# A change to a kernel

A Trainium2 kernel in Tile. Each change is traced through the code before it is run; then its result is given, and at the end why.

## The reference

~~~python
import numpy as np
import jax
import jax.numpy as jnp
def _softmax(x, axis=-1):
    return jax.nn.softmax(x, axis=axis)
def _gelu(x):
    return jax.nn.gelu(x, approximate=True)
def _silu(x):
    return jax.nn.silu(x)
def _sigmoid(x):
    return jax.nn.sigmoid(x)
def _layernorm(x, axis=-1, eps=1e-05):
    m = jnp.mean(x, axis=axis, keepdims=True)
    v = jnp.var(x, axis=axis, keepdims=True)
    return (x - m) / jnp.sqrt(v + eps)
def _scatter_add(tgt, idx, src, axis=0):
    return tgt.at[idx].add(src)
def _segment_sum(src, seg, n):
    return jax.ops.segment_sum(src, seg, n)
kernel_name = 'mk_macaron_d1_jaxref_r8_2745a8'
def setup_inputs(seed: int=0):
    np.random.seed(seed)
    _w = jnp.asarray
    def _L0_attn_setup():
        import jax, jax.numpy as jnp
        import numpy as np
        import math
        HIDDEN = 256
        NUM_HEADS = 16
        HEAD_SIZE = HIDDEN // NUM_HEADS
        BATCH = 2
        SEQ = 256
        key = jax.random.key(seed)
        k_x, k_wq, k_bq, k_wo, k_bo = jax.random.split(key, 5)
        scale_in = 1.0 / math.sqrt(HIDDEN)
        return {'x': jax.random.normal(k_x, (BATCH, SEQ, HIDDEN), dtype=jnp.float32), 'Wqkv': jax.random.normal(k_wq, (HIDDEN, 3 * HIDDEN), dtype=jnp.float32) * scale_in, 'bqkv': jax.random.normal(k_bq, (3 * HIDDEN,), dtype=jnp.float32) * 0.01, 'Wo': jax.random.normal(k_wo, (HIDDEN, HIDDEN), dtype=jnp.float32) * scale_in, 'bo': jax.random.normal(k_bo, (HIDDEN,), dtype=jnp.float32) * 0.01}
    _L0_attn_in = _L0_attn_setup()
    def _L0_ffn_setup():
        import jax, jax.numpy as jnp
        import numpy as np
        HIDDEN = 256
        N_EXPERTS = 8
        N_SHARED = 2
        TOP_K = 2
        MOE_FF = 176
        SHARED_FF = N_SHARED * MOE_FF
        SCALE = 2.5
        BATCH, SEQ = (2, 128)
        key = jax.random.key(seed)
        ks = jax.random.split(key, 8)
        s = 0.02
        return {'hidden_states': jax.random.normal(ks[0], (BATCH, SEQ, HIDDEN), jnp.float32), 'gate_w': jax.random.normal(ks[1], (N_EXPERTS, HIDDEN), jnp.float32) * s, 'shared_wg': jax.random.normal(ks[2], (SHARED_FF, HIDDEN), jnp.float32) * s, 'shared_wu': jax.random.normal(ks[3], (SHARED_FF, HIDDEN), jnp.float32) * s, 'shared_wd': jax.random.normal(ks[4], (HIDDEN, SHARED_FF), jnp.float32) * s, 'exp_wg': jax.random.normal(ks[5], (N_EXPERTS, MOE_FF, HIDDEN), jnp.float32) * s, 'exp_wu': jax.random.normal(ks[6], (N_EXPERTS, MOE_FF, HIDDEN), jnp.float32) * s, 'exp_wd': jax.random.normal(ks[7], (N_EXPERTS, HIDDEN, MOE_FF), jnp.float32) * s}
    _L0_ffn_in = _L0_ffn_setup()
    _d = {'L0_attn_x': _L0_attn_in['x'], 'L0_attn_Wqkv': _L0_attn_in['Wqkv'], 'L0_attn_bqkv': _L0_attn_in['bqkv'], 'L0_attn_Wo': _L0_attn_in['Wo'], 'L0_attn_bo': _L0_attn_in['bo'], 'L0_ffn_gate_w': _L0_ffn_in['gate_w'], 'L0_ffn_shared_wg': _L0_ffn_in['shared_wg'], 'L0_ffn_shared_wu': _L0_ffn_in['shared_wu'], 'L0_ffn_shared_wd': _L0_ffn_in['shared_wd'], 'L0_ffn_exp_wg': _L0_ffn_in['exp_wg'], 'L0_ffn_exp_wu': _L0_ffn_in['exp_wu'], 'L0_ffn_exp_wd': _L0_ffn_in['exp_wd']}
    _x0 = _d['L0_attn_x']
    _d['L0_attn_x'] = jax.random.normal(jax.random.fold_in(jax.random.key(seed), 1), (4, 512, 256), dtype=_x0.dtype)
    del _x0
    return _d
def reference(L0_attn_x, L0_attn_Wqkv, L0_attn_bqkv, L0_attn_Wo, L0_attn_bo, L0_ffn_gate_w, L0_ffn_shared_wg, L0_ffn_shared_wu, L0_ffn_shared_wd, L0_ffn_exp_wg, L0_ffn_exp_wu, L0_ffn_exp_wd):
    def _L0_attn_ref(x, Wqkv, bqkv, Wo, bo):
        import jax, jax.numpy as jnp
        import numpy as np
        import math
        HIDDEN = 256
        NUM_HEADS = 16
        HEAD_SIZE = HIDDEN // NUM_HEADS
        BATCH = 2
        SEQ = 256
        b, s, _ = x.shape
        kqv = x @ Wqkv + bqkv
        kqv = kqv.reshape(b, s, 3, NUM_HEADS, HEAD_SIZE)
        q = kqv[:, :, 0]
        k = kqv[:, :, 1]
        v = kqv[:, :, 2]
        scores = jnp.einsum('bsnh,btnh->bnst', k, q) / math.sqrt(HEAD_SIZE)
        ones = jnp.ones_like(scores)
        scores = jnp.triu(scores) + -10000.0 * jnp.tril(ones, k=-1)
        attn = jax.nn.softmax(scores, axis=2)
        out = jnp.einsum('bnkq,bknh->bqnh', attn, v)
        out = out.reshape(b, s, NUM_HEADS * HEAD_SIZE)
        return out @ Wo + bo
    def _L0_ffn_ref(hidden_states, gate_w, shared_wg, shared_wu, shared_wd, exp_wg, exp_wu, exp_wd):
        import jax, jax.numpy as jnp
        import numpy as np
        HIDDEN = 256
        N_EXPERTS = 8
        N_SHARED = 2
        TOP_K = 2
        MOE_FF = 176
        SHARED_FF = N_SHARED * MOE_FF
        SCALE = 2.5
        BATCH, SEQ = (2, 128)
        B, S, D = hidden_states.shape
        T = B * S
        xf = hidden_states.reshape(T, D)
        scores = jax.nn.sigmoid(xf @ gate_w.T)
        topk_w, topk_idx = jax.lax.top_k(scores, TOP_K)
        topk_w = topk_w / (topk_w.sum(axis=-1, keepdims=True) + 1e-20)
        topk_w = topk_w * SCALE
        shared_out = jax.nn.silu(xf @ shared_wg.T) * (xf @ shared_wu.T) @ shared_wd.T
        h = jax.nn.silu(jnp.einsum('td,efd->etf', xf, exp_wg)) * jnp.einsum('td,efd->etf', xf, exp_wu)
        all_out = jnp.einsum('etf,edf->etd', h, exp_wd)
        picked = all_out[topk_idx, jnp.arange(T)[:, None]]
        routed_out = (topk_w[..., None] * picked).sum(axis=1)
        return (shared_out + routed_out).reshape(B, S, D)
    x = L0_attn_x
    x = x + 0.5 * _L0_ffn_ref(_layernorm(x, axis=-1), L0_ffn_gate_w, L0_ffn_shared_wg, L0_ffn_shared_wu, L0_ffn_shared_wd, L0_ffn_exp_wg, L0_ffn_exp_wu, L0_ffn_exp_wd)
    x = x + _L0_attn_ref(_layernorm(x, axis=-1), L0_attn_Wqkv, L0_attn_bqkv, L0_attn_Wo, L0_attn_bo)
    x = x + 0.5 * _L0_ffn_ref(_layernorm(x, axis=-1), L0_ffn_gate_w, L0_ffn_shared_wg, L0_ffn_shared_wu, L0_ffn_shared_wd, L0_ffn_exp_wg, L0_ffn_exp_wu, L0_ffn_exp_wd)
    return x
_drawn_inputs = setup_inputs
def setup_inputs(seed=0):
    import zlib
    import numpy as np
    out = dict(_drawn_inputs(seed))
    spreads = {}
    factors = {'L0_attn_bqkv': 4.878,
     'L0_attn_bo': 5.872,
     'L0_ffn_gate_w': 8.569,
     'L0_ffn_shared_wg': 2.893,
     'L0_ffn_shared_wu': 2.862,
     'L0_ffn_shared_wd': 2.857,
     'L0_ffn_exp_wg': 2.721,
     'L0_ffn_exp_wu': 2.692,
     'L0_ffn_exp_wd': 2.679}
    for name, (base, spread) in spreads.items():
        noise = np.random.default_rng([zlib.crc32(name.encode()), seed]).standard_normal(out[name].shape)
        drawn = base * np.exp(spread * noise) if base else spread * noise
        out[name] = jnp.asarray(drawn.astype(out[name].dtype))
    for name, factor in factors.items():
        out[name] = (out[name] * factor).astype(out[name].dtype)
    return out
~~~

## The kernel

This version passes the check below. Parts that the changes do not touch are left out, as marked.

~~~python
from contextlib import ExitStack
import concourse.bass as bass
import concourse.tile as tile
from concourse import mybir
from concourse.masks import make_causal_mask, make_identity, make_lower_triangular
from concourse._compat import with_exitstack
F32 = mybir.dt.float32
I32 = mybir.dt.int32
U32 = mybir.dt.uint32
PE = mybir.EngineType.PE
SP = mybir.EngineType.SP
AF = mybir.ActivationFunctionType
ALU = mybir.AluOpType
AX = mybir.AxisListType
PSUM = bass.MemoryType.PSUM
DRAM = bass.MemoryType.DRAM
P = 128
B = 4
S = 512
D = 256
NT = S // P
KD = D // P
H = 16
HD = 16
NG = 4
NH = 2
E = 8
FE = 176
FS = 352
NC = 3
G2 = 2 * FE
FR = FE - P
HP = P // 2
T = B * S
W = D + 16
ROWS = T + P
PADROW = E * ROWS
GROUPS = [range(B), range(B - 1), range(B - 1, B)]
FIRST, MOST, LAST = range(3)
NBS = [len(bs) * S * 2 // P + E - 1 for bs in GROUPS]
NB = max(NBS)
EPS = 1e-5
SCALE = 2.5
MASKED = -10000.0
DROP = -1e30
BIG = 3e38
def rows_of(c):
    return min(P, FS - c * P)
@with_exitstack
def macaron(ctx: ExitStack, tc: tile.TileContext, x_in, wqkv_in, bqkv_in, wo_in, bo_in, gate_in,
            swg_in, swu_in, swd_in, egu_in, ewd_in, out):
    nc = tc.nc
    const = ctx.enter_context(tc.tile_pool(name="const", bufs=1))
    work = ctx.enter_context(tc.tile_pool(name="work", bufs=2))
    dram = ctx.enter_context(tc.tile_pool(name="dram", bufs=1, space=DRAM))
    ps = ctx.enter_context(tc.tile_pool(name="ps", bufs=2, space=PSUM))
    ctx.enter_context(tc.manual_schedule())
    def bank(name, tag, bufs=3):
        return ps.tile([P, S], F32, tag=tag, name=name, bufs=bufs)
    def dense(name):
        return bank(name, "dense", 2)
    xs = [const.tile([P, NT, D], F32, name=f"x{b}") for b in range(B)]
    def load_x(b, eng):
        eng.dma_start(out=xs[b], in_=x_in[b].rearrange("(n p) d -> p n d", p=P))
    gw = const.tile([P, KD, E], F32, name="gw")
    wsg = const.tile([P, KD, FS], F32, name="wsg")
    wsu = const.tile([P, KD, FS], F32, name="wsu")
    wsd = const.tile([P, NC, D], F32, name="wsd")
    wgu = const.tile([P, KD, E * G2], F32, name="wgu")
    wd = const.tile([P, 2, E * D], F32, name="wd")
    wqkv = const.tile([P, KD, 3 * D], F32, name="wqkv")
    wo = const.tile([P, KD, D], F32, name="wo")
    bv = const.tile([P, D], F32, name="bv")
    bo = const.tile([P, D], F32, name="bo")
    bqk = const.tile([P, 2, NH], F32, name="bqk")
# ... lines 76 to 84 left out
    for lo in (0, E * G2 // 2):
# ... lines 86 to 95 left out
    ident = const.tile([P, P], F32, name="ident")
    make_identity(nc, ident)
    power = const.tile([P, NT], F32, name="power")
    nc.vector.memset(power, -0.5)
    desc = const.tile([P, E], F32, name="desc")
    for e in range(E):
        nc.vector.memset(desc[:, e:e + 1], float(E - e))
    triangle = const.tile([P, S], F32, name="triangle")
    nc.gpsimd.memset(triangle, 0.0)
    make_causal_mask(nc, triangle[:, S - P:S], mask_val=DROP)
    later = const.tile([P, P], F32, name="later")
    make_lower_triangular(nc, later, val=1.0, diag=False)
    ones = const.tile([P, P], F32, name="ones")
    nc.gpsimd.memset(ones, 1.0)
    nfloor = const.tile([P, NT], F32, name="nfloor")
# ... lines 111 to 115 left out
    def numbers(pool, name, pattern, base=0, channel=0):
        t = pool.tile([P] + [n for _, n in pattern], F32, name=name)
        nc.gpsimd.iota(t, pattern=pattern, base=base, channel_multiplier=channel,
                       allow_small_or_imprecise_dtypes=True)
        return t
# ... lines 121 to 125 left out
    blank = const.tile([P, W], F32, name="blank")
# ... lines 127 to 130 left out
    ticked = const.tile([1, 1], F32, name="ticked")
    warm = const.tile([P, 1], F32, name="warm")
    nc.scalar.activation(warm, ones[:, 0:1], AF.Exp)
    dispatched, returned = {}, {}
    for g in range(len(GROUPS)):
        dispatched[g] = dram.tile([PADROW + P, W], F32, name=f"dispatched{g}")
        returned[g] = dram.tile([2 * T, D], F32, name=f"returned{g}")
    va = const.tile([P, NT, H, 32], F32, name="va")
    spread = [const.tile([P, NT, 4, 32], F32, name=f"spread{v}") for v in range(2)]
    own = const.tile([P, 2], F32, name="own")
    extra = const.tile([P, 2], F32, name="extra")
    qscale = const.tile([P, 2], F32, name="qscale")
    qbias = const.tile([P, 2, NH], F32, name="qbias")
    kbias = const.tile([P, 2, NH], F32, name="kbias")
    def blanks():
        nc.gpsimd.memset(va, 0.0)
        nc.gpsimd.memset(va[:, :, :, 0:1], 1.0)
        for v in range(2):
            nc.gpsimd.memset(spread[v], 0.0)
    def constants():
        blocks = ident.rearrange("p (r c) -> p r c", c=32)
        for v in range(2):
            nc.vector.tensor_reduce(own[:, v:v + 1], blocks[:, :, 16 * v:16 * v + 16], AX.XY, ALU.add)
            at0 = 16 * (1 - v)
            nc.vector.tensor_reduce(extra[:, v:v + 1], blocks[:, :, at0:at0 + 1], AX.XY, ALU.add)
        nc.vector.tensor_scalar(qscale, extra, -0.25, 0.25, ALU.mult, ALU.add)
        for v in range(2):
            nc.vector.tensor_scalar(qbias[:, v], bqk[:, 0], qscale[:, v:v + 1], None, ALU.mult)
            nc.vector.tensor_scalar(
                kbias[:, v], bqk[:, 1], own[:, v:v + 1], extra[:, v:v + 1], ALU.mult, ALU.add
            )
    stats, roots, shifts, normed = {}, {}, {}, {}
    def measure(b, tiles=range(NT)):
        if tiles[0] == 0:
            stats[b] = work.tile([P, NT, 2], F32, tag="mv", name="mv", bufs=4)
        for t in tiles:
            st = work.tile([P, 6], F32, tag="st", name="st", bufs=4)
            nc.vector.bn_stats(st, xs[b][:, t, :])
            nc.vector.bn_aggr(stats[b][:, t, :], st)
    def root(b):
        rs = work.tile([P, NT], F32, tag="rs", name="rs", bufs=4)
        nc.gpsimd.tensor_scalar(rs, stats[b][:, :, 1], EPS, None, ALU.add)
        nc.gpsimd.tensor_tensor(rs, rs, power, ALU.pow)
        roots[b] = rs
    def offset(b):
        shift = work.tile([P, NT], F32, tag="nmr", name="nmr", bufs=4)
        nc.vector.scalar_tensor_tensor(shift, stats[b][:, :, 0], -1.0, roots[b], ALU.mult, ALU.mult)
        shifts[b] = shift
    def scale(b, tiles=range(NT), pool=None):
        if tiles[0] == 0:
            normed[b] = (pool or work).tile([P, NT, W], F32, tag="xn", name="xn", bufs=4 if pool else 2)
        for t in tiles:
            nc.scalar.activation(
                normed[b][:, t, 0:D], xs[b][:, t, :], AF.Identity,
                bias=shifts[b][:, t:t + 1], scale=roots[b][:, t:t + 1],
            )
    def transposed(src, k, dst):
        pt = dense("pt")
        for t in range(NT):
            nc.tensor.transpose(pt[:, t * P:(t + 1) * P], src[:, t, k * P:(k + 1) * P], ident)
        nc.scalar.copy(dst[:, k, :], pt)
# ... lines 192 to 194 left out
    SYNC = mybir.DependencyInfo(mybir.DependencyClass.Sync, mybir.DependencyReason.DATA)
    def apart(group, members, ins):
        tc.declare_no_dep(ins, group=group, reason="distinct rows")
        tc.add_to_no_dep_group(group, ins)
        members.append(ins)
    def tick():
        nc.gpsimd.memset(ticked, 0.0)
    def after(ins, others):
        for o in others:
            tc.add_manual_dep(ins, o.name, SYNC, reason="rows written through indices")
    def small(tag, shape=(P, NT, E), pool=None):
        if pool:
            return pool.tile(list(shape), F32, tag=f"{tag}w", name=tag)
        return work.tile(list(shape), F32, tag=tag, name=tag)
    def over(v, n):
        return v.unsqueeze(2).to_broadcast([P, n, E])
    def logits(bs, b, half):
        if b == bs[0] and half == 0:
            pl = dense("pl")[:, 0:len(bs) * NT * E]
            tops[bs] = {"pl": pl.rearrange("p (t e) -> p t e", e=E)}
        pl = tops[bs]["pl"]
        for t in (2 * half, 2 * half + 1):
            for k in range(KD):
                nc.tensor.matmul(
                    pl[:, bs.index(b) * NT + t, :],
                    lhsT=rowsT[b][:, k, t * P:(t + 1) * P], rhs=gw[:, k, :],
                    start=(k == 0), stop=(k == KD - 1),
                )
    def sigmoid(bs, i, pool=None):
        r = tops[bs]
        if i == 0:
            r["sc"] = small("r_sc", (P, len(bs) * NT, E), pool)
            nc.vector.tensor_scalar(r["sc"], r["pl"], -80.0, None, ALU.max)
            nc.scalar.activation(r["sc"], r["sc"], AF.Exp, scale=-1.0)
        else:
            nc.vector.tensor_scalar(r["sc"], r["sc"], 1.0, None, ALU.add)
            nc.vector.reciprocal(r["sc"], r["sc"])
    def top(bs, n, pool=None):
        r, nt = tops[bs], len(bs) * NT
        if n == 0:
            r["best"] = small("r_best", (P, 2, nt), pool)
            r["hot"] = small("r_hot", (P, 2, nt, E), pool)
            src = r["sc"]
        else:
            src = small("r_rest", (P, nt, E), pool)
            nc.vector.scalar_tensor_tensor(src, r["hot"][:, 0], -4.0, r["sc"], ALU.mult, ALU.add)
        m = r["best"][:, n]
        nc.vector.tensor_reduce(m, src, AX.X, ALU.max)
        eq = small("r_eq", (P, nt, E), pool)
        nc.vector.tensor_tensor(eq, src, over(m, nt), ALU.is_equal)
        nc.vector.tensor_tensor(eq, eq, desc.unsqueeze(1).to_broadcast([P, nt, E]), ALU.mult)
        km = r[n] = small(f"r_km{n}", (P, nt), pool)
        nc.vector.tensor_reduce(km, eq, AX.X, ALU.max)
        nc.vector.tensor_tensor(r["hot"][:, n], eq, over(km, nt), ALU.is_equal)
        if n == 1:
            r["both"] = small("r_both", (P, nt, E), pool)
            nc.vector.tensor_tensor(r["both"], r["hot"][:, 0], r["hot"][:, 1], ALU.add)
            for i, b in enumerate(bs):
                own = slice(i * NT, (i + 1) * NT)
                tops[b] = {
                    "best": r["best"][:, :, own], "hot": r["hot"][:, :, own],
                    "both": r["both"][:, own], "first": r[0][:, own],
                }
    def count(group, b):
        bs = GROUPS[group]
        if b == bs[0]:
            counts[group] = const.tile([P, len(bs) * NT + 1, E], F32, name=f"counts{group}")
            nc.vector.memset(counts[group][:, 0], 0.0)
        cum = counts[group]
        for t in range(NT):
            n = (b - bs[0]) * NT + t
            nc.vector.tensor_tensor(cum[:, n + 1], cum[:, n], tops[b]["both"][:, t], ALU.add)
    def label(b):
        xn = normed[b]
        nc.gpsimd.memset(xn[:, :, D + 2:W], 0.0)
        nc.gpsimd.tensor_copy(xn[:, :, D], token[:, NT * b:NT * (b + 1)])
        nc.gpsimd.tensor_copy(xn[:, :, D + 1], tops[b]["first"])
    def rank(group, b):
        r = tops[b]
        n = (b - GROUPS[group][0]) * NT
        cum = counts[group][:, n:n + NT]
        pp = dense("pp")[:, 0:NT * E]
        both = r["both"]
        nc.tensor.matmul(pp, lhsT=later, rhs=both.rearrange("p t e -> p (t e)"), start=True, stop=False)
        nc.tensor.matmul(pp, lhsT=ones, rhs=cum.rearrange("p t e -> p (t e)"), start=False, stop=True)
        row = small("r_row")
        nc.vector.tensor_tensor(row, pp.rearrange("p (t e) -> p t e", e=E), first_row, ALU.add)
        sel = small("r_sel", (P, 2, NT, E))
        nc.vector.tensor_tensor(sel, r["hot"], row.unsqueeze(1).to_broadcast([P, 2, NT, E]), ALU.mult)
        dest = small("r_dest", (P, 2, NT))
        nc.vector.tensor_reduce(dest, sel, AX.X, ALU.add)
        at = r["at"] = work.tile([P, 2, NT], U32, tag="r_at", name="r_at")
        nc.vector.tensor_copy(at, dest)
    def gate(group, b):
        best = tops[b]["best"]
        den = small("r_den", (P, NT))
        nc.vector.scalar_tensor_tensor(den, best[:, 0], 1e-20, best[:, 1], ALU.add, ALU.add)
        rec = small("r_rec", (P, NT))
        nc.vector.reciprocal(rec, den)
        g = work.tile([P, 2, NT], F32, tag="gate", name="gate", bufs=B + 1)
        nc.vector.scalar_tensor_tensor(
            g, best, 0.5 * SCALE, rec.unsqueeze(1).to_broadcast([P, 2, NT]), ALU.mult, ALU.mult
        )
        gates[group, b] = g
    def send(group, b, i):
        t, n = i // 2, i % 2
        at = tops[b]["at"]
        tick()
        apart(f"moved{group}", moves[group], nc.gpsimd.indirect_dma_start(
            out=dispatched[group][:], out_offset=bass.IndirectOffsetOnAxis(ap=at[:, n, t:t + 1], axis=0),
            in_=normed[b][:, t, :], in_offset=None,
        ).ins)
    def value(ap, engine, top):
        return nc.values_load(
            ap, engines=[engine], min_val=0, max_val=top,
            skip_runtime_bounds_check_because="the table is made from counts that add up to the tokens",
        )
    tables = {}
    def plan(group, pool=None):
        nb, tiles = NBS[group], len(GROUPS[group]) * NT
        spare, used = None if pool else work.tile([P, S], F32, tag="h", name="spare", bufs=NC + 1), [0]
        def small(name, shape, dt=F32, keep=False):
            if pool or keep:
                return (pool or work).tile(list(shape), dt, tag=f"p_{name}{group}", name=f"p_{name}", bufs=1)
            n = shape[1] * (shape[2] if len(shape) > 2 else 1)
            lo, used[0] = used[0], used[0] + n
            t = spare[:, lo:lo + n]
            return t.rearrange("p (a b) -> p a b", b=shape[2]) if len(shape) > 2 else t
        total = dense("total")[:, 0:E]
        nc.tensor.matmul(total, lhsT=ones, rhs=counts[group][:, tiles], start=True, stop=True)
        apart(f"moved{group}", moves[group], nc.sync.dma_start(
            out=dispatched[group][PADROW:PADROW + P, :], in_=blank
        ).ins)
        pads = small("pads", (P, E), I32, True)
        nc.vector.tensor_tensor(pads, total, first_row[:, 0], ALU.add)
        for e in range(E):
            r = value(pads[0:1, e:e + 1], SP, PADROW - P)
            apart(f"moved{group}", moves[group], nc.sync.dma_start(
                out=dispatched[group][bass.ds(r, P), :], in_=blank
            ).ins)
        more = small("more", (P, E, tiles))
        nc.vector.tensor_tensor(
            more, total.unsqueeze(2).to_broadcast([P, E, tiles]),
            filled[:, 0:tiles].unsqueeze(1).to_broadcast([P, E, tiles]), ALU.is_gt,
        )
        need = small("need", (P, E))
        nc.vector.tensor_reduce(need, more, AX.X, ALU.add)
        end = small("end", (P, E))
        nc.vector.tensor_tensor_scan(end, ones[:, 0:E], need, 0.0, ALU.mult, ALU.add)
        ends = end.unsqueeze(1).to_broadcast([P, nb, E])
        past = small("past", (P, nb, E))
        nc.vector.tensor_tensor(past, block[:, 0:nb].unsqueeze(2).to_broadcast([P, nb, E]), ends, ALU.is_ge)
        ex = small("ex", (P, nb))
        nc.vector.tensor_reduce(ex, past, AX.X, ALU.add)
        nc.vector.tensor_tensor(past, past, ends, ALU.mult)
        st = small("st", (P, nb))
        nc.vector.tensor_reduce(st, past, AX.X, ALU.max)
        row = small("row", (P, nb))
        nc.vector.scalar_tensor_tensor(row, st, -float(P), block_row[:, 0:nb], ALU.mult, ALU.add)
        nc.vector.scalar_tensor_tensor(row, ex, float(ROWS), row, ALU.mult, ALU.add)
        rows_i = small("rows", (P, nb), I32, True)
        nc.vector.tensor_scalar(rows_i, row, float(PADROW), None, ALU.min)
        gu_i = small("gu", (P, nb), I32, True)
        nc.vector.tensor_scalar(gu_i, ex, E - 1.0, float(G2), ALU.min, ALU.mult)
        d_i = small("d", (P, nb), I32, True)
        nc.vector.tensor_scalar(d_i, ex, E - 1.0, float(D), ALU.min, ALU.mult)
        number = small("number", (P, nb), keep=True)
        nc.vector.tensor_scalar(number, ex, -1.0, float(E), ALU.mult, ALU.add)
        tables[group] = rows_i, gu_i, d_i, number
    def experts(fp, groups, beside):
        pairs = [(g, list(range(j, min(j + 2, NBS[g])))) for g in groups for j in range(0, NBS[g], 2)]
        AHEAD = 3
        xbs, wrs, ids, xTs, hTs = {}, {}, {}, {}, {}
        hbs = [fp.tile([P, 3, P], F32, name=f"hb{i}") for i in range(2)]
        for hb in hbs:
            nc.vector.memset(hb[:, 1], 0.0)
        def load(p):
            g, js = pairs[p]
            xb = fp.tile([P, 2, W], F32, tag="xb", name="xb", bufs=5)
            for i, j in enumerate(js):
                r = value(tables[g][0][0:1, j:j + 1], SP, PADROW)
                ins = nc.sync.dma_start(out=xb[:, i], in_=dispatched[g][bass.ds(r, P), :]).ins
                after(ins, moves[g])
            xbs[p] = xb
            if len(js) > 1:
                wr = wrs[p] = fp.tile([P, D], F32, tag="wr", name="wr", bufs=AHEAD + 4)
                o = value(tables[g][2][0:1, js[1]:js[1] + 1], SP, (E - 1) * D)
                nc.sync.dma_start(out=wr[HP:HP + FR], in_=ewd_in[P:FE, bass.ds(o, D)])
        def turn_rows(p):
# ... lines 384 to 389 left out
            xT = fp.tile([P, 2, KD, P], F32, tag="xT", name="xT", bufs=2)
            nc.scalar.copy(xT[:, 0:n], pt[:, 0:n])
            xTs[p] = xT
            second = fp.tile([P, 2], F32, tag="second", name="second", bufs=3)
# ... lines 394 to 396 left out
            to = fp.tile([P, 2], U32, tag="to", name="to", bufs=6)
# ... lines 398 to 401 left out
        def gate_up(p):
            g, js = pairs[p]
            xT, n = xTs.pop(p), len(js)
            a = fp.tile([P, 2, FE], F32, tag="ab", name="ab", bufs=2)
# ... lines 406 to 424 left out
        def turn_hidden(p):
            hb, n = hbs[p % 2], len(pairs[p][1])
            pt = dense("ht").rearrange("p (c q) -> p c q", q=P)
            for c in range(n + 1):
                nc.tensor.transpose(pt[:, c], hb[:, c], ident)
            hT = fp.tile([P, 3, P], F32, tag="hT", name="hT", bufs=2)
            nc.vector.tensor_copy(hT[:, 0:n + 1], pt[:, 0:n + 1])
            hTs[p] = hT
        def down(p):
            g, js = pairs[p]
            hT, n, to = hTs.pop(p), len(js), ids.pop(p)
            pys = [bank("yb", "b")[:, 0:D] for _ in js]
            os = [value(tables[g][2][0:1, j:j + 1], PE, (E - 1) * D) for j in js]
            for i, o in enumerate(os):
                nc.tensor.matmul(pys[i], lhsT=hT[:, 2 * i], rhs=wd[:, 0, bass.ds(o, D)], start=True, stop=False)
            rests = [wd[0:FR, 1, bass.ds(os[0], D)]]
            if n > 1:
                rests.append(wrs.pop(p)[HP:HP + FR])
            for i, rest in enumerate(rests):
                r = slice(i * HP, i * HP + FR)
                nc.tensor.matmul(pys[i], lhsT=hT[r, 1], rhs=rest, start=False, stop=True)
            y = fp.tile([P, 2, D], F32, tag="yb", name="yb", bufs=3)
            for i in range(n):
                (nc.vector.tensor_copy if i else nc.scalar.copy)(y[:, i], pys[i])
                tick()
                apart(f"back{g}", backs[g], nc.gpsimd.indirect_dma_start(
                    out=returned[g][:], out_offset=bass.IndirectOffsetOnAxis(ap=to[:, i:i + 1], axis=0),
                    in_=y[:, i], in_offset=None, bounds_check=2 * T - 1, oob_is_err=False,
                ).ins)
        N = len(pairs)
# ... lines 455 to 462 left out
            for f, *args in beside.get(s, ()):
                f(*args)
    fetched = {}
    def fetch(group, b, pool=None, both=False):
        ys = fetched[group, b] = (pool or work).tile(
            [P, 2, NT, D], F32, tag="ys", name="ys", bufs=B if pool else 1
        )
        for q in range(NT // 2):
            for n in range(2):
                lo = n * T + b * S + 2 * q * P
                ins = (nc.scalar if both and n else nc.sync).dma_start(
                    out=ys[:, n, 2 * q:2 * q + 2],
                    in_=returned[group][lo:lo + 2 * P, :].rearrange("(t p) d -> p t d", p=P),
                ).ins
                after(ins, backs[group])
    def merge(group, b, t):
        for n in range(2):
            nc.vector.scalar_tensor_tensor(
                xs[b][:, t], fetched[group, b][:, n, t], gates[group, b][:, n, t:t + 1], xs[b][:, t],
                ALU.mult, ALU.add,
            )
    def weighted(group, b, i):
        t, n = i // 2, i % 2
        y = fetched[group, b][:, n, t]
        nc.scalar.mul(y, y, gates[group, b][:, n, t:t + 1])
    def joined(group, b, i):
        t, n = i // 2, i % 2
        nc.gpsimd.tensor_tensor(xs[b][:, t], xs[b][:, t], fetched[group, b][:, n, t], ALU.add)
    def store(b, q):
        nc.sync.dma_start(
            out=out[b, 2 * q * P:(2 * q + 2) * P, :].rearrange("(n p) d -> p n d", p=P),
            in_=xs[b][:, 2 * q:2 * q + 2],
        )
    hs, pending, waiting = {}, [], []
    UNITS = NC + 2
    def shared(b, i, silu, ring):
        xnT = rowsT[b]
        if i < NC:
            c, m = i, rows_of(i)
            gs = []
            for w in (wsg, wsu):
                gs.append(bank("gs", "a"))
                for k in range(KD):
                    nc.tensor.matmul(
                        gs[-1][:m], lhsT=w[:, k, c * P:c * P + m], rhs=xnT[:, k, :],
                        start=(k == 0), stop=(k == KD - 1),
                    )
            def gated():
                h = hs[b, c] = work.tile([P, S], F32, tag="h", name="h", bufs=NC + 1)
                if silu:
                    nc.scalar.activation(h[:m], gs[0][:m], AF.Silu)
                else:
                    nc.scalar.activation(h[:m], gs[0][:m], AF.Tanh, scale=0.5)
                    nc.vector.scalar_tensor_tensor(h[:m], h[:m], 1.0, gs[0][:m], ALU.add, ALU.mult)
                nc.vector.scalar_tensor_tensor(
                    h[:m], h[:m], 1.0 if silu else 0.5, gs[1][:m], ALU.mult, ALU.mult
                )
            return gated
        q = i - NC
        po = (bank("po", "a") if ring else dense("po")).rearrange("p (i d) -> p i d", d=D)
        for i in range(2):
            t = 2 * q + i
            for c in range(NC):
                m = rows_of(c)
                nc.tensor.matmul(
                    po[:, i, :], lhsT=hs[b, c][:m, t * P:(t + 1) * P], rhs=wsd[:m, c, :],
                    start=(c == 0), stop=(c == NC - 1),
                )
        def added():
            xv = xs[b][:, 2 * q:2 * q + 2, :]
            nc.vector.scalar_tensor_tensor(xv, po, 0.5, xv, ALU.mult, ALU.add)
        return added
    def flush():
        while pending:
            pending.pop(0)()
    def fill(silu=True, lag=1, ring=False):
        flush()
        pending.append(shared(*waiting.pop(0), silu, ring))
        if not lag:
            flush()
    def wait_with(*bs):
        todo = [[(b, i) for i in range(UNITS)] for b in bs]
        waiting.extend(todo[0][:NC])
        for n, units in enumerate(todo):
            if n + 1 < len(todo):
                waiting.append(todo[n + 1][0])
            waiting.extend(units[NC:])
            if n + 1 < len(todo):
                waiting.extend(todo[n + 1][1:NC])
    LEAD = 10
    PER = 2 * NT
    TILES = [0, 3, 2, 1]
    def attention(ap, beside):
# ... lines 556 to 558 left out
        def turn_in(b, k):
            if k == 0:
                xnTs[b] = work.tile([P, KD, S], F32, tag="xnT", name="xnT")
            transposed(normed[b], k, xnTs[b])
        def project(b, half, s, k):
            if k == 0:
                pqs[b] = dense("pq")
            pq, c0 = pqs[b], s * D + half * P
            nc.tensor.matmul(
                pq, lhsT=wqkv[:, k, c0:c0 + P], rhs=xnTs[b][:, k, :], start=(k == 0), stop=(k == KD - 1)
            )
            if k < KD - 1:
                return
            name = ("qT", "kT")[s]
            to = ap.tile([P, 2, S], F32, tag=name, name=name, bufs=3)
            for v in range(2):
                if s == 0:
                    bias, scale = qbias[:, v, half:half + 1], qscale[:, v:v + 1]
                else:
                    bias, scale = kbias[:, v, half:half + 1], own[:, v:v + 1]
                nc.scalar.activation(to[:, v], pq, AF.Identity, bias=bias, scale=scale)
            (qs, ks)[s][b, half] = to
        def values(b, i, n):
# ... lines 582 to 595 left out
        def behind(b):
            bh = ap.tile([P, 2, H, 1 + HD], F32, tag="behind", name="behind")
            live = va[:, :, :, 0:1 + HD]
            nc.gpsimd.tensor_tensor(bh[:, 1], live[:, 2], live[:, 3], ALU.add)
            nc.gpsimd.tensor_tensor(bh[:, 0], live[:, 1], bh[:, 1], ALU.add)
            sums[b] = [bh[:, 0], bh[:, 1], live[:, 3]]
        def bias(b, q):
            xv = xs[b][:, 2 * q:2 * q + 2]
            nc.gpsimd.tensor_tensor(xv, xv, bo.unsqueeze(1).to_broadcast([P, 2, D]), ALU.add)
        def rows(r):
            return slice(32 * r, 32 * r + 32)
        def max_pair(w, pair):
            b, g, t = w // 16, w // 4 % 4, TILES[w % 4]
            half, v, n = g // 2, g % 2, (t + 1) * P
            if w % 16 == 0 and pair == 0:
                mxs[b] = ap.tile([P, NT, H], F32, tag="mx", name="mx", bufs=2)
# ... lines 612 to 625 left out
        def spread_out(j):
            b, g = j // 4, j % 4
            nc.vector.scalar_tensor_tensor(
                spread[g % 2][:, :, :, 16 * (1 - g % 2)], mxs[b][:, :, 4 * g:4 * g + 4], -1.0,
                nfloor.unsqueeze(2).to_broadcast([P, NT, 4]), ALU.mult, ALU.min,
            )
        def shift(j):
            b, g = j // 4, j % 4
            q, sp = qs[b, g // 2], spread[g % 2]
            pm = dense("pm")
            for t in range(NT):
                nc.tensor.transpose(pm[:, t * P:(t + 1) * P], sp[:, t].rearrange("p r c -> p (r c)"), ident)
            nc.vector.tensor_tensor(q[:, g % 2], q[:, g % 2], pm, ALU.add)
        def exp_pair(w, pair):
            b, g, c = w // 16, w // 4 % 4, w % 4
            half, v, n = g // 2, g % 2, S - c * P
            if w not in prs:
                prs[w] = ap.tile([P, 4, n], F32, tag=f"pr{c}", name=f"pr{c}", bufs=2 if c < 1 else 1)
# ... lines 644 to 656 left out
        def weigh(j, c):
            b, g = j // 4, j % 4
            if c == 0:
                avs[j] = dense("av")
            av = avs[j]
            pr = prs.pop(4 * j + c)
            for r in range(4):
                nc.tensor.matmul(
                    av[rows(r), c * P:S], lhsT=va[:, c, 4 * g + r, :], rhs=pr[:, r],
                    start=(c == 0), stop=(c == NT - 1),
                )
            if c == NT - 1:
                if g == 0:
                    oTs[b] = ap.tile([P, NG, S], F32, tag="oT", name="oT")
                nc.scalar.copy(oTs[b][:, g, :], av)
        def masked_weight(b):
            we = ap.tile([P, NT, H], F32, tag="we", name="we", bufs=1)
            nc.vector.scalar_tensor_tensor(
                we, mxs[b], -1.0, nfloor.unsqueeze(2).to_broadcast([P, NT, H]), ALU.mult, ALU.min
            )
            nc.vector.tensor_scalar(we, we, -MASKED, MASKED, ALU.min, ALU.add)
            nc.scalar.activation(we, we, AF.Exp)
            wes[b] = we
            os[b] = ap.tile([P, NT, H, 1 + HD], F32, tag="o", name="o")
        def masked(b, t):
            pw = dense("pw")[:, 0:H * (1 + HD)].rearrange("p (h d) -> p h d", d=1 + HD)
            nc.tensor.matmul(pw, lhsT=later, rhs=va[:, t, :, 0:1 + HD], start=True, stop=(t == NT - 1))
            if t < NT - 1:
                nc.tensor.matmul(pw, lhsT=ones, rhs=sums[b][t], start=False, stop=True)
            nc.vector.tensor_tensor(
                os[b][:, t], pw, wes[b][:, t].unsqueeze(2).to_broadcast([P, H, 1 + HD]), ALU.mult
            )
        def normalize(b, t):
            if t == 0:
                ats[b] = ap.tile([P, NT, D], F32, tag="at", name="at")
            pa = dense("pa")
            for g in range(NG):
                nc.tensor.transpose(pa[:, g * P:(g + 1) * P], oTs[b][:, g, t * P:(t + 1) * P], ident)
            o = os[b][:, t]
            nc.vector.tensor_tensor(o, o, pa.rearrange("p (h d) -> p h d", d=32)[:, :, 0:1 + HD], ALU.add)
            rc = ap.tile([P, H], F32, tag="rc", name="rc", bufs=2)
            nc.vector.reciprocal(rc, o[:, :, 0])
            nc.gpsimd.tensor_tensor(
                ats[b][:, t].rearrange("p (h d) -> p h d", d=HD), o[:, :, 1:1 + HD],
                rc.unsqueeze(2).to_broadcast([P, H, HD]), ALU.mult,
            )
        def turn(b, k):
            if k == 0:
                aTs[b] = work.tile([P, KD, S], F32, tag="fT", name="aT")
            transposed(ats[b], k, aTs[b])
        def output(b, i, n):
            if n == 0:
                pys[b] = dense("py").rearrange("p (j d) -> p j d", d=D)
            py, t = pys[b], 2 * i + n
            for k in range(KD):
                nc.tensor.matmul(
                    py[:, n], lhsT=aTs[b][:, k, t * P:(t + 1) * P], rhs=wo[:, k, :],
                    start=(k == 0), stop=(k == KD - 1),
                )
            if n == 1:
                xv = xs[b][:, 2 * i:2 * i + 2]
                nc.vector.tensor_tensor(xv, xv, py, ALU.add)
        def at_round(s, f, *args):
            beside.setdefault(s, []).append((f, args))
        NW = 16 * B
        for j in range(4 * B - 1):
# ... lines 723 to 758 left out
        def run(first, end):
            for s in range(first, end):
                u = s + LEAD
                if 0 <= u < 2 * NW:
                    max_pair(u // 2, u % 2)
                if 0 <= s < 2 * NW:
                    exp_pair(s // 2, 1 - s % 2)
                for f, args in beside.get(s, []):
                    f(*args)
        fetch(FIRST, 0)
        for _ in range(5):
            fill()
        for t in (0, 1):
            merge(FIRST, 0, t)
        for i in range(NT, 2 * NT):
            weighted(FIRST, 0, i)
            joined(FIRST, 0, i)
        measure(0)
        root(0)
        fill()
        offset(0)
        scale(0)
        fill(ring=True)
        for k in range(KD):
            turn_in(0, k)
        fill(ring=True)
        for half in range(2):
            for s in range(2):
                if (half, s) != (1, 1):
                    for k in range(KD):
                        project(0, half, s, k)
        flush()
        for k in range(KD):
            at_round(-LEAD, project, 0, 1, 1, k)
        for i in range(2):
            for n in range(2):
                at_round(-8 + 2 * i + n, values, 0, i, n)
        run(-LEAD, 2 * NW)
        b, j = B - 1, 4 * B - 1
        top((b - 1,), 1)
        count(MOST, b - 1)
        label(b - 1)
        for c in range(NT):
            weigh(j, c)
        fill()
        rank(MOST, b - 1)
        for i in range(2 * NT):
            send(MOST, b - 1, i)
        gate(MOST, b - 1)
        fill()
        normalize(b, 0)
        normalize(b, 1)
        normalize(b, 2)
        normalize(b, 3)
        fill()
        for k in range(KD):
            turn(b, k)
        plan(MOST)
        fill()
        for n in range(2):
            output(b, 0, n)
        measure(b, (0, 1))
        fill()
        for n in range(2):
            output(b, 1, n)
        measure(b, (2, 3))
        root(b)
    def turn_out(b, k, pool=None, tag="fT"):
        if k == 0:
            rowsT[b] = (pool or work).tile([P, KD, S], F32, tag=tag, name="fT", bufs=2)
        transposed(normed[b], k, rowsT[b])
    def start(fp):
        def turned(b):
            for k in range(KD):
                turn_out(b, k, fp if b < 2 else None)
        def scored(bs):
            for b in bs:
                for half in range(2):
                    logits(bs, b, half)
        def choose(bs, pool=None):
            sigmoid(bs, 1, pool)
            for n in range(2):
                top(bs, n, pool)
            for b in bs:
                count(FIRST, b)
        def scatter(b):
            rank(FIRST, b)
            label(b)
            for i in range(2 * NT):
                send(FIRST, b, i)
            gate(FIRST, b)
        def units(n):
            for _ in range(n):
                fill()
        wait_with(*range(B))
        measure(0)
# ... lines 855 to 857 left out
        scale(0, pool=fp)
# ... lines 859 to 862 left out
        scale(1, pool=fp)
# ... lines 864 to 896 left out
    kept = dram.tile([P, KD, S], F32, name="kept")
    def keep(b):
        nc.sync.dma_start(out=kept, in_=rowsT[b])
    def fetch_kept(b):
        rowsT[b] = work.tile([P, KD, S], F32, tag="xnT", name="kT")
        nc.sync.dma_start(out=rowsT[b], in_=kept)
    with tc.tile_pool(name="experts0", bufs=1) as fp:
# ... lines 904 to 906 left out
    def at_round(s, f, *args):
        beside.setdefault(s, []).append((f, args))
    for b in range(1, B):
        r0 = 8 * NT * b
        at_round(r0 - 44 if b > 1 else -LEAD, fetch, FIRST, b)
        for i in range(2 * NT):
            at_round(r0 - 39 + i, weighted, FIRST, b, i)
            at_round(r0 - 38 + i, joined, FIRST, b, i)
        for t in range(NT):
            at_round(r0 - 36 + 2 * t, measure, b, (t,))
        at_round(r0 - 29, root, b)
        at_round(r0 - 27, offset, b)
        for i in range(2):
            at_round(r0 - 26 + i, scale, b, (2 * i, 2 * i + 1))
    for b in range(B - 2):
        r0 = 8 * NT * b
        for t in range(NT):
            at_round(r0 + 55 + t, measure, b, (t,))
        at_round(r0 + 59, root, b)
        at_round(r0 + 61, offset, b)
        for i in range(2):
            at_round(r0 + 62 + i, scale, b, (2 * i, 2 * i + 1))
            at_round(r0 + 68 + i, turn_out, b, i)
            at_round(r0 + 71, logits, (b,), b, i)
        at_round(r0 + 72, sigmoid, (b,), 0)
        at_round(r0 + 73, sigmoid, (b,), 1)
        at_round(r0 + 74, top, (b,), 0)
        at_round(r0 + 75, top, (b,), 1)
        at_round(r0 + 76, count, MOST, b)
        at_round(r0 + 76, label, b)
        at_round(r0 + 77, rank, MOST, b)
        for i in range(2 * NT):
            at_round(r0 + 78 + i, send, MOST, b, i)
        at_round(r0 + 86, gate, MOST, b)
    b, r0 = B - 2, 8 * NT * (B - 2)
    for t in range(NT):
        at_round(r0 + 47 + t, measure, b, (t,))
    at_round(r0 + 51, root, b)
    at_round(r0 + 53, offset, b)
    for i in range(2):
        at_round(r0 + 54 + i, scale, b, (2 * i, 2 * i + 1))
        at_round(r0 + 56, turn_out, b, i)
        at_round(r0 + 59, logits, (b,), b, i)
    at_round(r0 + 60, sigmoid, (b,), 0)
    at_round(r0 + 61, sigmoid, (b,), 1)
    at_round(r0 + 62, top, (b,), 0)
    at_round(70, wait_with, 0)
    for s in (73, 78, 81, 86, 93):
        at_round(s, fill, False, 0)
    at_round(102, keep, 1)
    at_round(113, fetch_kept, 1)
    at_round(117, wait_with, 1)
    for s in (118, 121, 124, 127):
        at_round(s, fill, False)
    at_round(127, wait_with, 2)
    at_round(127, wait_with, 3)
    with tc.tile_pool(name="attention", bufs=1) as ap:
        attention(ap, beside)
    with tc.tile_pool(name="experts2", bufs=1) as fp:
        b = B - 1
        steps = {}
        def at_step(s, f, *args):
            steps.setdefault(s, []).append((f, *args))
        at_step(0, offset, b)
        at_step(0, scale, b)
        at_step(0, fill)
        at_step(1, flush)
        for k in range(KD):
            at_step(2, turn_out, b, k, None, "xnT")
        for half in range(2):
            at_step(3, logits, (b,), b, half)
        at_step(4, sigmoid, (b,), 0)
        at_step(5, sigmoid, (b,), 1)
        for n in range(2):
            at_step(5 + n, top, (b,), n)
        at_step(6, count, LAST, b)
        at_step(6, label, b)
        at_step(7, rank, LAST, b)
        for i in range(2 * NT):
            at_step(8 + i // 2, send, LAST, b, i)
        at_step(8, gate, LAST, b)
        at_step(9, plan, LAST, fp)
        n = (NBS[MOST] + 1) // 2 + (NBS[LAST] + 1) // 2
        for s in (10, 11, 12, n, n + 1):
            at_step(s, fill)
        at_step(13, flush)
        at_step(n + 2, flush)
        n = (NBS[MOST] + 1) // 2 + 2
        for c in range(B - 1):
            at_step(n + c, fetch, MOST, c, fp)
            for t in range(NT):
                at_step(n + 2 + 2 * c + t // 2, merge, MOST, c, t)
                if t % 2:
                    at_step(n + 2 + 2 * c + t // 2, store, c, t // 2)
        experts(fp, [MOST, LAST], steps)
        fetch(LAST, b, fp, True)
        for q in range(NT // 2):
            merge(LAST, b, 2 * q)
            for i in (4 * q + 2, 4 * q + 3):
                weighted(LAST, b, i)
                joined(LAST, b, i)
            store(b, q)
def kernel(**inputs):
    import numpy as np
    import concourse.bacc as bacc
    from concourse.bass_utils import run_bass_kernel_spmd
    a = {k.split("_", 1)[1]: np.asarray(v) for k, v in inputs.items()}
    heads = np.arange(D).reshape(NH, 4, 2, HD).transpose(0, 2, 1, 3).reshape(D)
    cols = np.concatenate([np.arange(2 * D), 2 * D + heads])
    given = {
        "x": a["attn_x"],
        "wqkv": a["attn_Wqkv"][:, cols],
        "bqkv": a["attn_bqkv"][cols],
        "wo": a["attn_Wo"][heads],
        "bo": a["attn_bo"],
        "gate": a["ffn_gate_w"].T,
        "swg": a["ffn_shared_wg"].T,
        "swu": a["ffn_shared_wu"].T,
        "swd": a["ffn_shared_wd"].T,
        "egu": np.concatenate([a["ffn_exp_wg"], a["ffn_exp_wu"]], axis=1).reshape(E * G2, D).T,
        "ewd": a["ffn_exp_wd"].transpose(2, 0, 1).reshape(FE, E * D),
    }
    nc = bacc.Bacc("TRN2", target_bir_lowering=False, num_devices=1)
    arrays, args = {}, []
    for name, v in given.items():
        v = np.ascontiguousarray(v)
        arrays[f"in_{name}"] = v
        args.append(nc.dram_tensor(f"in_{name}", v.shape, mybir.dt.from_np(v.dtype), kind="ExternalInput").ap())
    args.append(nc.dram_tensor("out", (B, S, D), F32, kind="ExternalOutput").ap())
    with tile.TileContext(nc) as tc:
        macaron(tc, *args)
    r = run_bass_kernel_spmd(nc, [arrays], core_ids=[0])
    return r.results[0]["out"]
~~~

## The check

Each version is built for the chip and then run in the instruction-level simulator with its race detector on. The run must end, and the outputs must be finite and agree with the reference within bounds. A version can fail by a data race, a semaphore race, a deadlock, NaN or inf, wrong values, a read of memory that it has not written, or a refusal by the build. The simulator fills memory that was never written with NaN and refuses most reads of bytes that still belong to an earlier tile. Tile gives a tile its slot at its first write; tiles of one tag take their slots in the order in which the code first writes them, while other ready work may be reordered; a deadlock over slots is found when the kernel is built.

## Change 1, to the kernel above

~~~diff
--- before.py
+++ after.py
@@ -463,16 +463,16 @@
             for f, *args in beside.get(s, ()):
                 f(*args)
     fetched = {}
-    def fetch(group, b, pool=None, both=False):
+    def fetch(group, b, pool=None, both=False, parts=((0, 1), (2, 3))):
         ys = fetched[group, b] = (pool or work).tile(
             [P, 2, NT, D], F32, tag="ys", name="ys", bufs=B if pool else 1
         )
-        for q in range(NT // 2):
+        for ts in parts:
             for n in range(2):
-                lo = n * T + b * S + 2 * q * P
+                lo, size = n * T + b * S + ts[0] * P, len(ts) * P
                 ins = (nc.scalar if both and n else nc.sync).dma_start(
-                    out=ys[:, n, 2 * q:2 * q + 2],
-                    in_=returned[group][lo:lo + 2 * P, :].rearrange("(t p) d -> p t d", p=P),
+                    out=ys[:, n, ts[0]:ts[-1] + 1],
+                    in_=returned[group][lo:lo + size, :].rearrange("(t p) d -> p t d", p=P),
                 ).ins
                 after(ins, backs[group])
     def merge(group, b, t):
@@ -500,7 +500,8 @@
         if i < NC:
             c, m = i, rows_of(i)
             gs = []
-            for w in (wsg, wsu):
+            def products(n):
+                w = (wsg, wsu)[n]
                 gs.append(bank("gs", "a"))
                 for k in range(KD):
                     nc.tensor.matmul(
@@ -517,10 +518,10 @@
                 nc.vector.scalar_tensor_tensor(
                     h[:m], h[:m], 1.0 if silu else 0.5, gs[1][:m], ALU.mult, ALU.mult
                 )
-            return gated
+            return products, gated
         q = i - NC
         po = (bank("po", "a") if ring else dense("po")).rearrange("p (i d) -> p i d", d=D)
-        for i in range(2):
+        def products(i):
             t = 2 * q + i
             for c in range(NC):
                 m = rows_of(c)
@@ -531,15 +532,28 @@
         def added():
             xv = xs[b][:, 2 * q:2 * q + 2, :]
             nc.vector.scalar_tensor_tensor(xv, po, 0.5, xv, ALU.mult, ALU.add)
-        return added
+        return products, added
     def flush():
         while pending:
             pending.pop(0)()
     def fill(silu=True, lag=1, ring=False):
         flush()
-        pending.append(shared(*waiting.pop(0), silu, ring))
+        products, post = shared(*waiting.pop(0), silu, ring)
+        for n in range(2):
+            products(n)
+        pending.append(post)
         if not lag:
             flush()
+    opened = []
+    def half(silu=True):
+        if not opened:
+            flush()
+            opened.append(shared(*waiting.pop(0), silu, False))
+            opened[0][0](0)
+        else:
+            products, post = opened.pop()
+            products(1)
+            post()
     def wait_with(*bs):
         todo = [[(b, i) for i in range(UNITS)] for b in bs]
         waiting.extend(todo[0][:NC])
@@ -696,7 +710,7 @@
             nc.vector.tensor_tensor(o, o, pa.rearrange("p (h d) -> p h d", d=32)[:, :, 0:1 + HD], ALU.add)
             rc = ap.tile([P, H], F32, tag="rc", name="rc", bufs=2)
             nc.vector.reciprocal(rc, o[:, :, 0])
-            nc.gpsimd.tensor_tensor(
+            (nc.gpsimd if b < B - 1 else nc.vector).tensor_tensor(
                 ats[b][:, t].rearrange("p (h d) -> p h d", d=HD), o[:, :, 1:1 + HD],
                 rc.unsqueeze(2).to_broadcast([P, H, HD]), ALU.mult,
             )
@@ -795,25 +809,18 @@
                 at_round(-8 + 2 * i + n, values, 0, i, n)
         run(-LEAD, 2 * NW)
         b, j = B - 1, 4 * B - 1
-        top((b - 1,), 1)
-        count(MOST, b - 1)
-        label(b - 1)
         for c in range(NT):
             weigh(j, c)
-        fill()
-        rank(MOST, b - 1)
-        for i in range(2 * NT):
+        for i in range(2, 2 * NT):
             send(MOST, b - 1, i)
         gate(MOST, b - 1)
         fill()
-        normalize(b, 0)
-        normalize(b, 1)
-        normalize(b, 2)
-        normalize(b, 3)
+        fill()
+        for t in range(NT):
+            normalize(b, t)
         fill()
         for k in range(KD):
             turn(b, k)
-        plan(MOST)
         fill()
         for n in range(2):
             output(b, 0, n)
@@ -942,22 +949,26 @@
     for t in range(NT):
         at_round(r0 + 47 + t, measure, b, (t,))
     at_round(r0 + 51, root, b)
-    at_round(r0 + 53, offset, b)
+    at_round(r0 + 52, offset, b)
     for i in range(2):
-        at_round(r0 + 54 + i, scale, b, (2 * i, 2 * i + 1))
-        at_round(r0 + 56, turn_out, b, i)
-        at_round(r0 + 59, logits, (b,), b, i)
-    at_round(r0 + 60, sigmoid, (b,), 0)
-    at_round(r0 + 61, sigmoid, (b,), 1)
-    at_round(r0 + 62, top, (b,), 0)
+        at_round(r0 + 53 + i, scale, b, (2 * i, 2 * i + 1))
+        at_round(r0 + 55, turn_out, b, i)
+        at_round(r0 + 57, logits, (b,), b, i)
+        at_round(r0 + 58 + i, sigmoid, (b,), i)
+        at_round(r0 + 59 + i, top, (b,), i)
+        at_round(r0 + 62 + i, send, MOST, b, i)
+    at_round(r0 + 60, count, MOST, b)
+    at_round(r0 + 60, label, b)
+    at_round(r0 + 61, rank, MOST, b)
+    at_round(r0 + 61, plan, MOST)
     at_round(70, wait_with, 0)
     for s in (73, 78, 81, 86, 93):
         at_round(s, fill, False, 0)
     at_round(102, keep, 1)
     at_round(113, fetch_kept, 1)
     at_round(117, wait_with, 1)
-    for s in (118, 121, 124, 127):
-        at_round(s, fill, False)
+    for s in (118, 119, 120, 121, 122, 123, 125, 127):
+        at_round(s, half, False)
     at_round(127, wait_with, 2)
     at_round(127, wait_with, 3)
     with tc.tile_pool(name="attention", bufs=1) as ap:
@@ -987,10 +998,11 @@
         at_step(8, gate, LAST, b)
         at_step(9, plan, LAST, fp)
         n = (NBS[MOST] + 1) // 2 + (NBS[LAST] + 1) // 2
-        for s in (10, 11, 12, n, n + 1):
-            at_step(s, fill)
+        for at in (10, 11, 12):
+            at_step(at, fill)
         at_step(13, flush)
-        at_step(n + 2, flush)
+        for f in (fill, fill, flush):
+            at_step(n + 2, f)
         n = (NBS[MOST] + 1) // 2 + 2
         for c in range(B - 1):
             at_step(n + c, fetch, MOST, c, fp)
@@ -999,13 +1011,15 @@
                 if t % 2:
                     at_step(n + 2 + 2 * c + t // 2, store, c, t // 2)
         experts(fp, [MOST, LAST], steps)
-        fetch(LAST, b, fp, True)
-        for q in range(NT // 2):
-            merge(LAST, b, 2 * q)
-            for i in (4 * q + 2, 4 * q + 3):
-                weighted(LAST, b, i)
-                joined(LAST, b, i)
-            store(b, q)
+        fetch(LAST, b, fp, True, ((0,), (3,), (1,), (2,)))
+        for i in (2 * NT - 2, 2 * NT - 1):
+            weighted(LAST, b, i)
+            joined(LAST, b, i)
+        merge(LAST, b, 0)
+        merge(LAST, b, 1)
+        store(b, 0)
+        merge(LAST, b, 2)
+        store(b, 1)
 def kernel(**inputs):
     import numpy as np
     import concourse.bacc as bacc
~~~

### Trace

1. The diff, hunk by hunk.
 - `fetch` gains `parts`: row ranges of `returned[group]` and slices of `ys`.
 - `shared` now returns `products` and a post step. It touches "a" banks, one "dense" bank and tag "h".
 - `fill` calls `products(0)`, `products(1)`. The new `half` splits a unit over two calls through `opened`.
 - `normalize` for `b = B - 1` multiplies on `nc.vector`.
 - The tail after `run` loses `top`, `count`, `label`, one `fill`, `rank`, two sends and `plan(MOST)`.
 - The batch 2 schedule is earlier and takes in `top(…,1)`, `count`, `label`, `rank`, `plan`, two sends.
 - Four `fill` rounds become eight `half` rounds.
 - experts2: two fills move to step n + 2.
 - The final `fetch`/`merge` order changes.

2. `fetch`. With the default parts, `ts = (0, 1)` gives `lo = n*T + b*S`, `size = 256`, destination `0:2`; `(2, 3)` gives `+256` and `2:4`, as before. With `((0,), (3,), (1,), (2,))` every tile of `ys` is written once per n: (3,) gives `lo + 384`, size 128, destination `3:4`. Each carries `after(ins, backs[group])`. Closed.

3. `shared` and names. In the first branch `c`, `m`, `gs`, `b` are closed over, and `products(0)` then `products(1)` append `gs[0]`, `gs[1]`, which `gated` reads later. In the second branch `products(i)` has its own `i`, `c`, `m`. Is the function `half` shadowed by `for half in range(2)` in experts2? That loop runs after `at_round(s, half, False)` has stored the object and after `attention` has run. The loops in `start` and `attention` are local. Closed.

4. `half` by hand. `wait_with(1)` at 117 queues (1,0)…(1,4). Rounds 118/119 do (1,0), 120/121 do (1,1), 122/123 do (1,2), 125/127 do (1,3). The old rounds 118, 121, 124, 127 also covered four units, so (1,4) is still first afterwards. For (1,0), `gs[0]` holds an "a" bank for a round; `max_pair` stops when `u = s + 10` reaches 128, so at s = 118. Does `po` of (1,3), a "dense" bank held from 125 to 127, block the other tiles of two buffers? That depends on whether `av` of j = 14 is also open, set in lines 723 to 758, which are left out; nothing printed shows a cycle.

5. `normalize` on vector: `o`, `rc` and `ats` are SBUF F32 and start at partition 0; vector may read and write them. Tile orders it after `reciprocal`. Closed.

6. Fills in the tail. Old: five, covering (1,4), (2,0)…(2,3). New: `fill()`, `fill()`, then one each after `normalize`, `turn` and `output(b, 0, …)`: five again. Experts2 then takes (2,4), (3,0)…(3,2), and both (3,3), (3,4) at n + 2. NBS[MOST] = 31, NBS[LAST] = 15, so n = 16 + 8 = 24 and n + 2 = 26, a step that already held `flush`. Both units add into `xs[3]` before the final merges. Closed.

7. `plan(MOST)` at 125 (r0 = 64, r0 + 61). `count` of batch 2 is at r0 + 60 = 124, so `counts[MOST][:, 12]` is complete. `spare` is the next "h" tile after the three of batch 1; with four buffers it takes the slot of hs[0,2], last read by the fill at 93. (2,0) then finds a free slot: hs[1,0]'s last reader (1,4) is issued before it. Blanks go to `total + first_row`, rows beyond any token, so later sends are distinct; experts2's `load` waits on all of `moves[MOST]`. Closed.

8. Sends: 0 and 1 at rounds 126 and 127 (r0 + 62 + i), and 2 to 7 after `run`. `label` at 124 and `rank` at 125 precede them. All eight are issued once. Closed.

9. Batch 2's chain in order. `scale` is at 117, 118, `turn_out` at 119, both `logits` at 121. Inside the one loop stand:
 `at_round(r0 + 58 + i, sigmoid, (b,), i)`
 `at_round(r0 + 59 + i, top, (b,), i)`
 For i = 0 this registers `sigmoid(…,0)` at 122 and `top(…,0)` at 123. For i = 1 it registers `sigmoid(…,1)` at 123 and `top(…,1)` at 124. Round 123 holds two of them: which runs first?

10. `at_round` does `beside.setdefault(s, []).append((f, args))`, and `run` walks `beside.get(s, [])` in that order. The loop body for i = 0 finishes before that for i = 1, so `top(…,0)` stands ahead of `sigmoid(…,1)` in round 123. The old lines had separate rounds: sigmoid 1 at 125, top 0 at 126. Does a dependency restore the intended order? Tile follows reads and writes in the order traced: `top` reads `r["sc"]` as it stands, and the in-place `+1` and `reciprocal` become a write after that read. So no.

11. What `top(…,0)` then reads. After `sigmoid(…,0)`, `r["sc"]` holds `Exp` with `scale=-1.0`, that is exp(−logit); the ScalarE page of the Trainium skill gives func(scale·in + bias). The maximum of exp(−logit) is the lowest logit. `hot[:, 0]` marks the worst expert and `best[:, 0]` is a number that can exceed 1. Then `sigmoid(…,1)` makes `sc` the true sigmoid, and `top(…,1)` takes the largest sigmoid outside that expert, normally the best one.

12. Consequences for the 512 tokens of batch 2. `both` still marks two distinct experts, so counts, ranks and destination rows stay in range. `gate` forms 1.25·best/(sum), where `best[:, 0]` is exp(−lowest logit). With `gate_w` of deviation about 0.17 over 256 normed features, logits spread by about 2.7, so a lowest logit near −4 gives about 50 against at most 1. Nearly all weight goes to the worst expert, on an output of some tenths per element. exp is bounded by the −80 clamp, so nothing becomes inf.

13. The remaining tail: `merge(LAST, b, 0)`, 1, 2 plus `weighted`/`joined` for i = 6, 7 cover tile 3; `store(b, 0)` follows tiles 0 and 1, `store(b, 1)` follows 2 and 3. Closed.

14. Weighing. The order in round 123 is certain on every schedule, since it is the traced program itself. The "dense" hold of step 4 is only possible and rests on unseen lines. The run should end with finite outputs, and batch 2's second feed-forward should be routed to wrong experts with wrong gates, far beyond tolerance.

Verdict before the run: it gives wrong values (chance of passing: 3 in 100).

### Result

The version gave wrong values.

~~~text
output 0 (4, 512, 256): relative error 1.826e-01 (under 2e-2 is asked for); farthest at (2, 49, 105): -1.1625169515609741 for 1.2940579652786255
~~~

## Trying a fix

Steps 9 to 11 found this fault: the farthest element, (2, 49, 105), is in batch 2, whose `top((b,), 0)` reads `r["sc"]` in round 123 ahead of `sigmoid((b,), 1)`. The repair must register round 123's sigmoid first and keep the new rounds.

~~~diff
--- before.py
+++ after.py
@@ -956,6 +956,7 @@
         at_round(r0 + 57, logits, (b,), b, i)
         at_round(r0 + 58 + i, sigmoid, (b,), i)
+        at_round(r0 + 62 + i, send, MOST, b, i)
+    for i in range(2):
         at_round(r0 + 59 + i, top, (b,), i)
-        at_round(r0 + 62 + i, send, MOST, b, i)
     at_round(r0 + 60, count, MOST, b)
     at_round(r0 + 60, label, b)
~~~

Both `sigmoid` entries now precede both `top` entries in registration, so round 123 finishes the reciprocal before the first maximum. Round 124 still runs `top(…,1)` before `count` and `label`. No tile, slot or PSUM bank is added, and the order of first writes within each tag stays. A second wrong value in batch 2 or in the final merges could hide behind the first, but the traced parts look sound and the run already ended without a race or deadlock. Chance of passing: 93 in 100.

The patched version passed the check.

The run confirms that round 123's order was the fault: with it mended the outputs agree with the reference, though the patched version was not run on a chip. The patch cures the fault and gives up no round or overlap of the change. Dropping `top` back by one round would also order the calls, but would need `count` and `label` moved to r0 + 61, ahead of `rank` there. The other hunks passed only together, so none is proven alone.

## Why change 1 failed

The rule comes from the code: `at_round` appends, `run` calls the list in that order, and this makes it program order. Tile then keeps a read before a write traced later, even when the write was meant to come first.

Before the change `sigmoid` 1 and `top` 0 had separate rounds, r0 + 61 and r0 + 62, which protected them. A chip would execute that same wrong program and give wrong values too.

The trace in hindsight. Steps 9 to 11 decided it, and they hold. Step 12's estimate fits a finite error; its size of the expert output was a guess.

One detail of step 1 is false: the tail does not lose a `fill`. The diff moves it behind `gate`, and five remain, as step 6 counts; the verdict did not rest on it. Step 4 rested on left-out lines for the "dense" bank that `po` holds from 125 to 127. The patched version keeps those `half` rounds and passes, so no slot deadlock arises there. It also keeps the early `plan`, the split sends, the vector `normalize` and the new `fetch` parts, which the check accepts together.

To carry over. When a schedule changes, as when separate lines are merged into one loop, list the calls that land in the same round in the order they are registered, and check that each write comes before the reads that are meant to follow it.
